# A change to a kernel

A Trainium2 kernel in Tile. Each change is traced through the code before it is run; then its result is given, and at the end why.

## The inputs

From the reference program:

~~~python
kernel_name = 'mk_adj_preln_d2_adj_512_86c548'
def setup_inputs(seed: int = 0):
    np.random.seed(seed)
    _w = jnp.asarray
    def _rec_inputs():
        import jax
        import jax.numpy as jnp
        _gk = jax.random.key(seed)
        x = -0.0003929 + 0.9999 * jax.random.normal(jax.random.fold_in(_gk, 1), (32, 512, 512), jnp.float32)
        _w = (1.0 + jnp.arange(512, dtype=jnp.float32)) ** -0.5
        _w = _w / _w.mean()
        _pij = jnp.clip(0.0078125 * _w[:, None] * _w[None, :], 0.0, 1.0)
        _a = jax.random.uniform(jax.random.fold_in(_gk, 2), (512, 512)) < _pij
        _a = jnp.logical_or(_a, jnp.eye(512, dtype=bool))
        _af = _a.astype(jnp.float32)
        _af = _af * jax.random.uniform(jax.random.fold_in(_gk, 3), (512, 512), jnp.float32, 0.05, 1)
        adj = _af
        return x, adj
    x, adj = _rec_inputs()
    def _L0_gnn_setup():
        import jax, jax.numpy as jnp
        import numpy as np
        B, N, D, O = (8, 4096, 512, 512)
        key = jax.random.key(seed)
        k1, k2, k3, k4 = jax.random.split(key, 4)
        x = jax.random.normal(k1, (B, N, D), dtype=jnp.float32)
        adj = jax.random.uniform(k2, (N, N), dtype=jnp.float32)
        weight = jax.random.normal(k3, (D, O), dtype=jnp.float32) * 0.02
        bias = jax.random.normal(k4, (O,), dtype=jnp.float32) * 0.02
        return {'x': x, 'adj': adj, 'weight': weight, 'bias': bias}
    _L0_gnn_all = _L0_gnn_setup()
    _L0_gnn_in = {k: v for k, v in _L0_gnn_all.items() if k in ('weight', 'bias', )}
    del _L0_gnn_all
    def _L1_gnn_setup():
        import jax, jax.numpy as jnp
        import numpy as np
        B, N, D, H = (4, 2048, 512, 8)
        HD = D // H
        key = jax.random.key(seed)
        ks = jax.random.split(key, 10)
        x = jax.random.normal(ks[0], (B, N, D), dtype=jnp.float32)
        adj = (jax.random.uniform(ks[1], (N, N)) < 0.1).astype(jnp.float32)
        s = 1.0 / np.sqrt(D)
        Wq = jax.random.normal(ks[2], (D, D), dtype=jnp.float32) * s
        Wk = jax.random.normal(ks[3], (D, D), dtype=jnp.float32) * s
        Wv = jax.random.normal(ks[4], (D, D), dtype=jnp.float32) * s
        Wo = jax.random.normal(ks[5], (D, D), dtype=jnp.float32) * s
        bq = jnp.zeros((D,), jnp.float32)
        bk = jnp.zeros((D,), jnp.float32)
        bv = jnp.zeros((D,), jnp.float32)
        bo = jnp.zeros((D,), jnp.float32)
        return {'x': x, 'adj': adj, 'Wq': Wq, 'bq': bq, 'Wk': Wk, 'bk': bk, 'Wv': Wv, 'bv': bv, 'Wo': Wo, 'bo': bo}
    _L1_gnn_all = _L1_gnn_setup()
    _L1_gnn_in = {k: v for k, v in _L1_gnn_all.items() if k in ('Wq', 'bq', 'Wk', 'bk', 'Wv', 'bv', 'Wo', 'bo', )}
    del _L1_gnn_all
    return {
        "x": x,
        "adj": adj,
        "L0_gnn_weight": _L0_gnn_in["weight"],
        "L0_gnn_bias": _L0_gnn_in["bias"],
        "L1_gnn_Wq": _L1_gnn_in["Wq"],
        "L1_gnn_bq": _L1_gnn_in["bq"],
        "L1_gnn_Wk": _L1_gnn_in["Wk"],
        "L1_gnn_bk": _L1_gnn_in["bk"],
        "L1_gnn_Wv": _L1_gnn_in["Wv"],
        "L1_gnn_bv": _L1_gnn_in["bv"],
        "L1_gnn_Wo": _L1_gnn_in["Wo"],
        "L1_gnn_bo": _L1_gnn_in["bo"],
    }
~~~

## The kernel

This version passes the check below. Parts that the changes do not touch are left out, as marked.

~~~python
from contextlib import ExitStack
import concourse.bass as bass
import concourse.tile as tile
from concourse import mybir
from concourse.masks import make_identity
from concourse._compat import with_exitstack
F32 = mybir.dt.float32
I32 = mybir.dt.int32
U32 = mybir.dt.uint32
AF = mybir.ActivationFunctionType
ALU = mybir.AluOpType
AX = mybir.AxisListType
PSUM = bass.MemoryType.PSUM
DRAM = bass.MemoryType.DRAM
P = 128
HD = 64
EPS = 1e-5
NEG = 1e9
R = 3
@with_exitstack
def gnn_two_layers(ctx: ExitStack, tc: tile.TileContext, x, adj, w0, b0, wq, bq, wk, bk, wv, bv, wo, bo, out):
    nc = tc.nc
    B, N, D = x.shape
# ... lines 24 to 112 stand in the diff
        return t[:, 2 * chunks:2 * chunks + 2, cols * half:(cols + 1) * half]
    def sum_a(s, t, i, half=HALF):
        a11, a12, a21, a22 = blk(t, 0, 0, half), blk(t, 1, 0, half), blk(t, 0, 1, half), blk(t, 1, 1, half)
        if i == 0:
            nc.vector.tensor_add(s[:, 0], a21, a22)
        elif i == 1:
            nc.vector.tensor_sub(s[:, 1], s[:, 0], a11)
        elif i == 2:
# ... lines 121 to 134 stand in the diff
                for k in range(2):
                    nc.tensor.matmul(bank[:, m, :], lhs[:, k, m * P:(m + 1) * P], rhs[:, k, :],
                                     start=(first and m == 0 and k == 0), stop=(k == 1), skip_group_check=True)
        u, v, w = None, None, None
        for piece in ("p1", "p5", "u2", "c11", "c22", "c12", "c21"):
            if piece == "p1":
                u = bank = ps_m.tile([P, 2, HALF], F32, name="mm")
                gemm(u, blk(a, 0, 0, half), blk(bt, 0, 0), True)
            elif piece == "p5":
                v = bank = ps_m.tile([P, 2, HALF], F32, name="mm")
                gemm(v, sa[:, 0], sb[:, 0], True)
            elif piece == "u2":
                bank = u
                gemm(u, sa[:, 1], sb[:, 1], False)
            elif piece == "c11":
                w = bank = ps_m.tile([P, 2, HALF], F32, name="mm")
                gemm(w, blk(a, 1, 0, half), blk(bt, 1, 0), True)
            elif piece == "c22":
                bank = u
                gemm(u, sa[:, 2], sb[:, 2], False)
            elif piece == "c12":
                bank = v
                gemm(v, sa[:, 3], blk(bt, 1, 1), False)
            else:
                bank = u
                gemm(u, blk(a, 1, 1, half), sb[:, 3], False)
            meanwhile = yield
            for f in meanwhile or ():
                f()
            take(piece, bank)
    PLACE = {"p1": (0, 0), "p5": (1, 1), "u2": (0, 1), "c11": (0, 0), "c22": (1, 1), "c12": (0, 1), "c21": (1, 0)}
    def take_new(t):
        def take(piece, bank):
            dst = blk(t, *PLACE[piece])
            if piece in ("c11", "c22", "c12"):
                nc.vector.tensor_add(dst, bank, dst)
            else:
                nc.scalar.copy(dst, bank)
        return take
    def take_z(t, b):
        def take(piece, bank):
            i, k = PLACE[piece]
            cols = slice(k * HALF, (k + 1) * HALF)
            dst = t[:, i, cols]
            nc.vector.tensor_add(dst, bank[:, 0, :], dst if piece in ("c11", "c22", "c12") else cvo[:, cols])
            if piece in ("c12", "c21"):
                nc.sync.dma_start(Z[b][i * P:(i + 1) * P, :], t[:, i, :])
        return take
    def take_onto(t):
        def take(piece, bank):
# ... lines 185 to 301 stand in the diff
        if i == 0:
# ... lines 303 to 314 stand in the diff
        nc.sync.dma_start(HS[b].rearrange("(c p) d -> p c d", p=P)[:, c:c + 2, :], H1[b][:, c:c + 2, :])
    def get_h(b):
        HC[b] = work.tile([P, R, D], F32, name="hc")
        for r in range(R):
            nc.gpsimd.indirect_dma_start(
                out=HC[b][:, r, :], out_offset=None, in_=HS[b],
                in_offset=bass.IndirectOffsetOnAxis(ap=listed[:, r:r + 1], axis=0))
    def transpose_h(b, r):
        if r == 0:
            HT[b] = work.tile([P, DC, R * P], F32, name="hT")
        pt = ps_t.tile([P, DC, P], F32, name="pt")
# ... lines 326 to 328 left out
    def hT_sum(b, i):
        if i == 0:
            HTS[b] = work.tile([P, 4, 2, P], F32, name="hTs")
        sum_a(HTS[b], HT[b], i, P)
    def layer1(b):
        Z[b] = dram.tile([R * P, D], F32, name="z")
        zs = work.tile([P, R, D], F32, name="zs")
        bank = ps_m.tile([P, 2, HALF], F32, name="mm")
        flat = bank.rearrange("p a n -> p (a n)")
        for d in range(DC):
            nc.tensor.matmul(flat, HT[b][:, d, 2 * P:3 * P], wvo[:, d, :], start=(d == 0), stop=(d == DC - 1))
            if d % 2 == 1:
                for f in (yield) or ():
                    f()
        nc.vector.tensor_add(zs[:, 2, :], flat, cvo)
        nc.sync.dma_start(Z[b][2 * P:3 * P, :], zs[:, 2, :])
        yield from product(HT[b], HTS[b], wvo, wvo_t, take_z(zs, b), P)
    def finish(b):
        for c in range(C):
            nc.gpsimd.indirect_dma_start(
                out=X[b][:, c, :], out_offset=None, in_=Z[b],
                in_offset=bass.IndirectOffsetOnAxis(ap=place[:, c:c + 1], axis=0), compute_op=ALU.add)
    def store(b):
        for c in range(C):
            nc.sync.dma_start(out[b, c * P:(c + 1) * P, :], X[b][:, c, :])
    def run(steps, work_by_step):
        if steps is None:
            for todo in work_by_step:
                for f in todo:
                    f()
            return
        next(steps)
        for todo in work_by_step:
            try:
# ... lines 363 to 383 stand in the diff
                if 0 <= batch < B:
                    todo[step].append(lambda: f(batch, *args))
            put(b - 2, 1, finish)
            put(b + 2, 2, load_x)
            for i in range(4):
                put(b + 1, i, h0_sum, i)
            for r in range(R):
                put(b - 1, 3 + r, transpose_h, r)
            for step, c in ((4, 0), (5, 1), (9, 2), (10, 3)):
# ... lines 393 to 399 stand in the diff
            put(b, 7, lambda b: halves[1].stats(0))
            put(b, 7, lambda b: halves[0].offset())
            put(b, 8, lambda b: halves[0].relu(0))
            put(b, 8, lambda b: halves[1].stats(1))
            put(b, 8, lambda b: halves[1].power())
            put(b, 9, lambda b: halves[0].relu(1))
            put(b, 9, put_h, 0)
            put(b, 9, lambda b: halves[1].offset())
            put(b, 10, lambda b: halves[1].relu(0))
            put(b, 10, lambda b: halves[1].relu(1))
            put(b, 11, put_h, 2)
            put(b - 2, 12, store)
            put(b, 13, get_h)
            for step, i in ((11, 0), (11, 1), (12, 2), (12, 3)):
# ... lines 414 to 440 stand in the diff
    ps_t = ctx.enter_context(tc.tile_pool(name="ps_t", bufs=2, space=PSUM))
# ... lines 442 to 450 stand in the diff
        return t
    def load_row(v, name):
        t = consts.tile([P, D], F32, name=name)
        nc.gpsimd.dma_start(t, bass.AP(tensor=v.tensor, offset=v.offset, ap=[[0, P], [1, D]]))
        return t
    def load_col(v, name):
        t = consts.tile([P, DC], F32, name=name)
        nc.gpsimd.dma_start(t, v.rearrange("(c p) -> p c", p=P))
# ... lines 459 to 470 stand in the diff
        nc.vector.tensor_scalar(mask[:, c, :], mask[:, c, :], 1.0, NEG, op0=ALU.subtract, op1=ALU.mult)
    def norm_relu(src, dst):
        st = small.tile([P, nc.vector.BN_STATS_DIM], F32, name="st")
        nc.vector.bn_stats(st, src)
        mv = small.tile([P, nc.vector.BN_AGGR_DIM], F32, name="mv")
        nc.vector.bn_aggr(mv, st)
        ve = small.tile([P, 1], F32, name="ve")
        nc.vector.tensor_scalar_add(ve, mv[:, 1:2], EPS)
        rstd = small.tile([P, 1], F32, name="rstd")
        nc.gpsimd.tensor_tensor(rstd, ve, mhalf, ALU.pow)
        nc.vector.tensor_scalar(dst, src, mv[:, 0:1], 0.0, op0=ALU.subtract, op1=ALU.max)
        nc.scalar.activation(dst, dst, AF.Copy, scale=rstd)
# ... lines 483 to 494 stand in the diff
        nc.scalar.copy(YT[b][:, d, :], ps)
    def layer0(b, c):
# ... lines 497 to 509 stand in the diff
        nc.vector.tensor_copy(H1T[b][:, :, c * P:(c + 1) * P], pt)
    def query(b, o):
        if o == 0:
            Q[b] = work.tile([P, DC, N], F32, name="q")
        ps = ps_m.tile([P, N], F32, name="mm")
        for d in range(DC):
            nc.tensor.matmul(ps, wq_s[:, d, o * P:(o + 1) * P], H1T[b][:, d, :], start=(d == 0), stop=(d == DC - 1))
        nc.vector.tensor_scalar(Q[b][:, o, :], ps, bq_c[:, o:o + 1], HD ** -0.5, op0=ALU.add, op1=ALU.mult)
    def key(b, o):
        if o == 0:
            K[b] = work.tile([P, DC, N], F32, name="k")
        ps = ps_m.tile([P, N], F32, name="mm")
# ... lines 522 to 524 left out
    def value(b, c):
        if c == 0:
            V[b] = work.tile([P, C, D], F32, name="v")
        ps = ps_m.tile([P, D], F32, name="mm")
# ... lines 529 to 531 left out
    E, PT = {}, {}
# ... lines 533 to 538 left out
    def scores(g):
        b, p, c0 = where(g)
        tiles = []
        for dc, s in TILES:
            c, rows = c0 + dc, slice(s * HD, (s + 1) * HD)
            ps = ps_s.tile([P, N], F32, name="s")
            nc.tensor.matmul(ps, Q[b][rows, p, c * P:(c + 1) * P], K[b][rows, p, :], start=True, stop=True)
            tiles.append(ps)
        for (dc, s), ps in zip(TILES, tiles):
            e = work.tile([P, N], F32, name="e", bufs=7)
            nc.vector.tensor_add(e, ps, mask[:, c0 + dc, :])
            nmax = small.tile([P, 1], F32, name="nmax")
            nc.vector.tensor_reduce(nmax, e, AX.X, ALU.max, negate=True)
            rs = small.tile([P, 1], F32, name="rs")
            nc.scalar.activation(e, e, AF.Exp, bias=nmax, accum_out=rs)
            ri = small.tile([P, 1], F32, name="ri")
            nc.vector.reciprocal(ri, rs)
            nc.vector.tensor_scalar_mul(e, e, ri)
            E[g, dc, s] = e
    def transpose_p(g, dc, s):
# ... lines 559 to 565 stand in the diff
            nc.tensor.transpose(pt[:, k, :], e[:, k * P:(k + 1) * P], ident)
# ... lines 567 to 573 stand in the diff
                h = 2 * p + s
                nc.tensor.matmul(ps[s * HD:(s + 1) * HD, :], V[b][:, k, h * HD:(h + 1) * HD], PT[b, p, s][:, k, :],
                                 start=(k == 0), stop=(k == C - 1))
        nc.scalar.copy(OT[b][:, p, :], ps)
    def project(b, c):
# ... lines 579 to 586 stand in the diff
            plan.setdefault(divmod(first + i, 4), []).append((piece, ahead, i))
    at(0, aggregate, 1)
    at(4, project, -1)
    at(8, lambda b, i: load_x(b), 2, n=1)
    at(8, layer0, 1)
    at(14, transpose_h, 1)
    at(18, query, 1)
    at(22, key, 1)
    at(26, value, 1)
    at(20, ln0, 2)
# ... lines 597 to 623 left out
def kernel(**inputs):
# ... lines 625 to 631 left out
    for name in _INS:
        a = _np.ascontiguousarray(inputs[name])
        arrays[f"in_{name}_dram"] = a
        args.append(nc.dram_tensor(f"in_{name}_dram", a.shape, _mybir.dt.from_np(a.dtype), kind="ExternalInput").ap())
    for i, (shape, dtype) in enumerate(_OUTS):
        dt = _mybir.dt.from_np(_np.dtype(dtype))
        args.append(nc.dram_tensor(f"out_{i}_dram", shape, dt, kind="ExternalOutput").ap())
# ... lines 639 to 643 left out
~~~

## The check

Each version is built for the chip and then run in the instruction-level simulator with its race detector on. The run must end, and the outputs must be finite and agree with the reference within bounds. A version can fail by a data race, a semaphore race, a deadlock, NaN or inf, wrong values, a read of memory that it has not written, or a refusal by the build. The simulator fills memory that was never written with NaN and refuses most reads of bytes that still belong to an earlier tile. Tile gives a tile its slot at its first write; tiles of one tag take their slots in the order in which the code first writes them, while other ready work may be reordered; a deadlock over slots is found when the kernel is built.

## Change 1, to the kernel above

~~~diff
--- before.py
+++ after.py
@@ -24,89 +24,159 @@
     C = N // P
     DC = D // P
     keep = ctx.enter_context(tc.tile_pool(name="keep", bufs=1))
-    sel = keep.tile([P, C, N], F32, name="sel")
+    def big(name):
+        return keep.tile([P, C, N], F32, name=name)
+    xs, hs = [big(f"x{i}") for i in range(5)], [big(f"h0_{i}") for i in range(2)]
+    adjT, yT, w0_s, sel = big("adjT"), big("yT"), big("w0_s"), big("sel")
+    wv_s, wo_s = xs[3], xs[4]
+    b0_r = keep.tile([P, D], F32, name="b0_r")
     used = keep.tile([P, C], F32, name="used")
     before = keep.tile([P, C], F32, name="before")
+    idx = keep.tile([P, C, 8], U32, name="idx")
     flag = keep.tile([1, 1], I32, name="flag")
-    adjT = keep.tile([P, C, N], F32, name="adjT")
     ident = keep.tile([P, P], F32, name="ident")
     ones = keep.tile([P, P], F32, name="ones")
-    make_identity(nc, ident)
-    nc.gpsimd.memset(ones, 1.0)
-    with ExitStack() as tmp:
+    mhalf = keep.tile([P, C], F32, name="mhalf")
+    kept = dict(xs=xs, hs=hs, adjT=adjT, yT=yT, w0_s=w0_s, sel=sel, wv_s=wv_s, wo_s=wo_s, b0_r=b0_r, used=used,
+                before=before, idx=idx, ident=ident, ones=ones, mhalf=mhalf)
+    with ExitStack() as tmp, tc.manual_schedule():
         look = tmp.enter_context(tc.tile_pool(name="look", bufs=1))
-        ps_l = tmp.enter_context(tc.tile_pool(name="ps_l", bufs=2, space=PSUM))
+        small = tmp.enter_context(tc.tile_pool(name="small0", bufs=4))
+        ps_l = tmp.enter_context(tc.tile_pool(name="ps_l", bufs=1, space=PSUM))
         mask = look.tile([P, C, N], F32, name="mask")
-        nc.sync.dma_start(mask, adj.rearrange("(c p) m -> p c m", p=P))
+        for c in range(C):
+            nc.sync.dma_start(mask[:, c, :], adj[c * P:(c + 1) * P, :])
+            nc.scalar.dma_start(xs[0][:, c, :], x[0, c * P:(c + 1) * P, :])
+        make_identity(nc, ident)
+        nc.gpsimd.memset(ones, 1.0)
+        nc.gpsimd.memset(mhalf, -0.5)
+        wt = [look.tile([P, DC, D], F32, name=f"wt{i}") for i in range(2)]
+        bt = [look.tile([P, DC], F32, name=f"bt{i}") for i in range(2)]
+        for t, v in zip(bt, (bq, bk)):
+            nc.gpsimd.dma_start(t, v.rearrange("(c p) -> p c", p=P))
+        nc.gpsimd.dma_start(b0_r, bass.AP(tensor=b0.tensor, offset=b0.offset, ap=[[0, P], [1, D]]))
+        def load_w(eng, t, w):
+            eng.dma_start(t, w.rearrange("(c p) o -> p c o", p=P))
+        load_w(nc.scalar, wt[0], wq)
+        load_w(nc.sync, wt[1], wk)
+        load_w(nc.scalar, w0_s, w0)
+        if B > 1:
+            load_w(nc.sync, xs[1], x[1])
+        load_w(nc.scalar, wv_s, wv)
+        load_w(nc.sync, wo_s, wo)
+        norms = [Norm(nc, small, mhalf, xs[0], hs[0], [0, 1]), Norm(nc, small, mhalf, xs[0], hs[0], [2, 3])]
+        pts = [ps_l.tile([P, C, P], F32, name=f"pt{m}") for m in range(C)]
+        for c in range(C):
+            for m in range(C):
+                nc.tensor.transpose(pts[m][:, c, :], mask[:, c, m * P:(m + 1) * P], ident)
+            norms[c // 2].stats(c % 2)
+            if c == 1:
+                norms[0].power()
+            if c == 2:
+                norms[0].offset()
+        norms[1].power()
+        for i in range(2):
+            norms[0].relu(i)
+        for m in range(C):
+            eng = (nc.scalar.copy, nc.scalar.copy, nc.vector.tensor_copy, nc.vector.tensor_copy)[m]
+            eng(adjT[:, m, :], pts[m].rearrange("p c q -> p (c q)"))
+        norms[1].offset()
+        for i in range(2):
+            norms[1].relu(i)
         sums = look.tile([P, 4], F32, name="sums")
-        for i, (w, v) in enumerate([(wq, bq), (wk, bk)]):
-            t = look.tile([P, DC, D], F32, name="wt", bufs=2)
-            nc.scalar.dma_start(t, w.rearrange("(c p) o -> p c o", p=P))
-            nc.scalar.activation(t, t, AF.Square, accum_out=sums[:, 2 * i:2 * i + 1])
-            t = look.tile([P, DC], F32, name="bt", bufs=2)
-            nc.gpsimd.dma_start(t, v.rearrange("(c p) -> p c", p=P))
-            nc.scalar.activation(t, t, AF.Square, accum_out=sums[:, 2 * i + 1:2 * i + 2])
-        for m in range(C):
-            pt = ps_l.tile([P, C, P], F32, name="pt")
-            for c in range(C):
-                nc.tensor.transpose(pt[:, c, :], mask[:, c, m * P:(m + 1) * P], ident)
-            nc.scalar.copy(adjT[:, m, :], pt.rearrange("p c q -> p (c q)"))
         top = look.tile([P, C, 8], F32, name="top")
         for c in range(C):
             nc.vector.tensor_scalar(mask[:, c, :], mask[:, c, :], 1.0, NEG, op0=ALU.subtract, op1=ALU.mult)
             nc.vector.max(top[:, c, :], mask[:, c, :])
             nc.vector.tensor_scalar(sel[:, c, :], mask[:, c, :], top[:, c, 0:1], None, op0=ALU.is_equal)
-        picked = ps_l.tile([P, C], F32, name="picked", bufs=1)
-        for m in range(C):
-            for c in range(C):
-                nc.tensor.matmul(picked[:, m:m + 1], sel[:, c, m * P:(m + 1) * P], ones[:, 0:1],
-                                 start=(c == 0), stop=(c == C - 1))
-        nc.vector.tensor_scalar_min(used, picked, 1.0)
-        chunk = ps_l.tile([P, C], F32, name="chunk", bufs=1)
-        nc.tensor.matmul(chunk, ones, used, start=True, stop=True)
-        nc.vector.memset(before[:, 0:1], 0.0)
-        for m in range(1, C):
-            nc.vector.tensor_add(before[:, m:m + 1], before[:, m - 1:m], chunk[:, m - 1:m])
-        rows = look.tile([P, 1], F32, name="rows")
-        nc.vector.tensor_add(rows, before[:, C - 1:C], chunk[:, C - 1:C])
-        nc.vector.tensor_scalar(rows, rows, float(R * P), None, op0=ALU.is_le)
-        total = ps_l.tile([P, 4], F32, name="total", bufs=1)
-        nc.tensor.matmul(total, ones, sums, start=True, stop=True)
-        need = look.tile([P, 1], F32, name="need")
-        nc.vector.tensor_reduce(need, total, AX.X, ALU.add)
-        nc.vector.tensor_scalar(need, need, 130.0, 1000.0, op0=ALU.mult, op1=ALU.add)
+        both = look.tile([P, N], F32, name="both")
+        nc.vector.tensor_add(both, sel[:, 0, :], sel[:, 1, :])
+        for c in range(2, C):
+            nc.vector.tensor_add(both, both, sel[:, c, :])
         gap = look.tile([P, C], F32, name="gap")
         nc.vector.tensor_sub(gap, top[:, :, 0], top[:, :, 1])
         least = look.tile([P, 1], F32, name="least")
         nc.vector.tensor_reduce(least, gap, AX.X, ALU.min)
+        for d in range(DC):
+            ps = ps_l.tile([P, N], F32, name="mm", bufs=2)
+            for m in range(C):
+                nc.tensor.matmul(ps, hs[0][:, m, d * P:(d + 1) * P], adjT[:, m, :], start=(m == 0), stop=(m == C - 1))
+            nc.scalar.copy(yT[:, d, :], ps)
+            if d < 2:
+                nc.scalar.activation(wt[d], wt[d], AF.Square, accum_out=sums[:, 2 * d:2 * d + 1])
+            if d == 2:
+                for i in range(2):
+                    nc.scalar.activation(bt[i], bt[i], AF.Square, accum_out=sums[:, 2 * i + 1:2 * i + 2])
+                few = ps_l.tile([P, 4, C], F32, name="few")
+                for m in range(C):
+                    nc.tensor.matmul(few[:, 0, m:m + 1], both[:, m * P:(m + 1) * P], ones[:, 0:1], start=True, stop=True)
+                nc.vector.tensor_scalar_min(used, few[:, 0, :], 1.0)
+                many = ps_l.tile([P, 4, C], F32, name="many")
+                nc.tensor.matmul(many[:, 0, :], ones, used, start=True, stop=True)
+                nc.tensor.matmul(many[:, 1, :], ones, sums, start=True, stop=True)
+        rows = look.tile([P, 1], F32, name="rows")
+        nc.vector.tensor_reduce(rows, many[:, 0, :], AX.X, ALU.add)
+        nc.vector.tensor_scalar(rows, rows, float(R * P), None, op0=ALU.is_le)
+        need = look.tile([P, 1], F32, name="need")
+        nc.vector.tensor_reduce(need, many[:, 1, :], AX.X, ALU.add)
+        nc.vector.tensor_scalar(need, need, 130.0, 1000.0, op0=ALU.mult, op1=ALU.add)
         sure = look.tile([P, 1], F32, name="sure")
         nc.vector.tensor_tensor(sure, least, need, ALU.is_gt)
         nc.vector.tensor_mul(sure, sure, rows)
-        count = ps_l.tile([1, 1], F32, name="count", bufs=1)
-        nc.tensor.matmul(count, sure, ones[:, 0:1], start=True, stop=True)
-        nc.vector.tensor_copy(flag, count)
+        nc.tensor.matmul(few[0:1, 1, 0:1], sure, ones[:, 0:1], start=True, stop=True)
+        nc.vector.tensor_copy(flag, few[0:1, 1, 0:1])
+        nc.vector.memset(before[:, 0:1], 0.0)
+        for m in range(1, C):
+            nc.vector.tensor_add(before[:, m:m + 1], before[:, m - 1:m], many[:, 0, m - 1:m])
+        for c in range(C):
+            nc.vector.max_index(idx[:, c, :], top[:, c, :], mask[:, c, :])
     single = nc.values_load(flag[0:1, 0:1])
     with tc.If(single > P - 1) as cmp:
-        single_path(tc, x, w0, b0, wv, bv, wo, bo, out, adjT, sel, used, before, ident, ones)
+        single_path(tc, x, bv, bo, out, kept)
     with cmp.Else():
-        general_path(tc, x, adj, w0, b0, wq, bq, wk, bk, wv, bv, wo, bo, out, adjT, sel, ident)
+        general_path(tc, x, adj, wq, bq, wk, bk, bv, bo, out, kept)
+class Norm:
+    def __init__(self, nc, small, mhalf, src, dst, chunks):
+        self.nc, self.small, self.mhalf = nc, small, mhalf
+        self.src, self.dst, self.chunks = src, dst, chunks
+        n = len(chunks)
+        self.mv = small.tile([P, n, nc.vector.BN_AGGR_DIM], F32, name="mv")
+        self.rstd = small.tile([P, n], F32, name="rstd")
+        self.off = small.tile([P, n], F32, name="off")
+    def stats(self, i):
+        st = self.small.tile([P, self.nc.vector.BN_STATS_DIM], F32, name="st")
+        self.nc.vector.bn_stats(st, self.src[:, self.chunks[i], :])
+        self.nc.vector.bn_aggr(self.mv[:, i, :], st)
+    def power(self):
+        n = len(self.chunks)
+        ve = self.small.tile([P, n], F32, name="ve")
+        self.nc.vector.tensor_scalar_add(ve, self.mv[:, :, 1], EPS)
+        self.nc.gpsimd.tensor_tensor(self.rstd, ve, self.mhalf[:, 0:n], ALU.pow)
+    def offset(self):
+        self.nc.vector.scalar_tensor_tensor(self.off, self.mv[:, :, 0], -1.0, self.rstd, op0=ALU.mult, op1=ALU.mult)
+    def relu(self, i):
+        c = self.chunks[i]
+        self.nc.scalar.activation(self.dst[:, c, :], self.src[:, c, :], AF.Relu,
+                                  bias=self.off[:, i:i + 1], scale=self.rstd[:, i:i + 1])
 @with_exitstack
-def single_path(ctx: ExitStack, tc: tile.TileContext, x, w0, b0, wv, bv, wo, bo, out, adjT, sel, used, before,
-                ident, ones):
+def single_path(ctx: ExitStack, tc: tile.TileContext, x, bv, bo, out, kept):
     nc = tc.nc
     B, N, D = x.shape
     C, DC = N // P, D // P
     HALF = N // 2
+    xs, hs, adjT, yT, w0_s, sel, wv_s, wo_s, b0_r, used, before, idx, ident, ones, mhalf = (
+        kept[k] for k in ("xs", "hs", "adjT", "yT", "w0_s", "sel", "wv_s", "wo_s", "b0_r", "used", "before", "idx",
+                          "ident", "ones", "mhalf"))
     consts = ctx.enter_context(tc.tile_pool(name="consts", bufs=1))
-    xpool = ctx.enter_context(tc.tile_pool(name="xpool", bufs=5))
     work = ctx.enter_context(tc.tile_pool(name="work", bufs=1))
     small = ctx.enter_context(tc.tile_pool(name="small", bufs=4))
     ps_m = ctx.enter_context(tc.tile_pool(name="ps_m", bufs=6, space=PSUM))
     ps_t = ctx.enter_context(tc.tile_pool(name="ps_t", bufs=2, space=PSUM))
     dram = ctx.enter_context(tc.tile_pool(name="dram", bufs=3, space=DRAM))
-    X, H0, H0S, YT, H1, HS, HC, HT, HTS, ZS, Z = {}, {}, {}, {}, {}, {}, {}, {}, {}, {}, {}
+    X, H0 = {0: xs[0], 1: xs[1]}, {0: hs[0]}
+    H0S, H1, HS, HC, HT, HTS, Z = {}, {}, {}, {}, {}, {}, {}
     def load_x(b):
-        X[b] = xpool.tile([P, C, D], F32, name="x")
+        X[b] = xs[b % 5]
         for c in range(C):
             nc.sync.dma_start(X[b][:, c, :], x[b, c * P:(c + 1) * P, :])
     def blk(t, chunks, cols, half=HALF):
@@ -121,14 +191,16 @@
             nc.vector.tensor_sub(s[:, 2], a11, a21)
         else:
             nc.vector.tensor_sub(s[:, 3], a12, s[:, 1])
-    def sums_b(eng, t, name):
-        s = consts.tile([P, 4, 2, HALF], F32, name=name)
+    def sum_b(s, t, i):
         b11, b12, b21, b22 = blk(t, 0, 0), blk(t, 0, 1), blk(t, 1, 0), blk(t, 1, 1)
-        eng.tensor_sub(s[:, 0], b12, b11)
-        eng.tensor_sub(s[:, 1], b22, s[:, 0])
-        eng.tensor_sub(s[:, 2], b22, b12)
-        eng.tensor_sub(s[:, 3], b21, s[:, 1])
-        return s
+        if i == 0:
+            nc.vector.tensor_sub(s[:, 0], b12, b11)
+        elif i == 1:
+            nc.vector.tensor_sub(s[:, 1], b22, s[:, 0])
+        elif i == 2:
+            nc.vector.tensor_sub(s[:, 2], b22, b12)
+        else:
+            nc.vector.tensor_sub(s[:, 3], b21, s[:, 1])
     def product(a, sa, bt, sb, take, half=HALF):
         def gemm(bank, lhs, rhs, first):
             for m in range(half // P):
@@ -185,117 +257,84 @@
             dst = blk(t, *PLACE[piece])
             nc.vector.tensor_add(dst, bank, dst)
         return take
-    load_x(0)
-    w0_s = consts.tile([P, DC, D], F32, name="w0_s")
-    nc.sync.dma_start(w0_s, w0.rearrange("(c p) o -> p c o", p=P))
-    b0_r = consts.tile([P, D], F32, name="b0_r")
-    nc.gpsimd.dma_start(b0_r, bass.AP(tensor=b0.tensor, offset=b0.offset, ap=[[0, P], [1, D]]))
-    load_x(1)
-    mhalf = consts.tile([P, C], F32, name="mhalf")
-    nc.gpsimd.memset(mhalf, -0.5)
+    adjT_s, w0_t, wvo_t = (consts.tile([P, 4, 2, HALF], F32, name=n) for n in ("adjT_s", "w0_t", "wvo_t"))
     wvo = consts.tile([P, DC, D], F32, name="wvo")
     cvo = consts.tile([P, D], F32, name="cvo")
+    bv_c = consts.tile([P, DC], F32, name="bv_c")
     listed = consts.tile([P, R], I32, name="listed")
     place = consts.tile([P, C], I32, name="place")
+    pos = consts.tile([P, C], F32, name="pos")
     yTs = sel.rearrange("p c (a n) -> p c a n", a=2)
+    wvT = work.tile([P, DC, D], F32, name="zs")
     def fold_weights():
-        with ExitStack() as tmp:
-            fold = tmp.enter_context(tc.tile_pool(name="fold", bufs=1))
-            wv_s = fold.tile([P, DC, D], F32, name="wv_s")
-            nc.scalar.dma_start(wv_s, wv.rearrange("(c p) o -> p c o", p=P))
-            wo_s = fold.tile([P, DC, D], F32, name="wo_s")
-            nc.scalar.dma_start(wo_s, wo.rearrange("(c p) o -> p c o", p=P))
-            bv_c = fold.tile([P, DC], F32, name="bv_c")
-            nc.gpsimd.dma_start(bv_c, bv.rearrange("(c p) -> p c", p=P))
-            nc.gpsimd.dma_start(cvo, bass.AP(tensor=bo.tensor, offset=bo.offset, ap=[[0, P], [1, D]]))
-            wvT = fold.tile([P, DC, D], F32, name="wvT")
+        for j in range(DC):
+            pt = ps_t.tile([P, DC, P], F32, name="pt")
+            for i in range(DC):
+                nc.tensor.transpose(pt[:, i, :], wv_s[:, i, j * P:(j + 1) * P], ident)
+            nc.scalar.copy(wvT[:, j, :], pt.rearrange("p c q -> p (c q)"))
+            if j % 2 == 1:
+                for f in (yield) or ():
+                    f()
+        for i in range(DC):
+            ps = ps_m.tile([P, D], F32, name="mm")
             for j in range(DC):
-                pt = ps_t.tile([P, DC, P], F32, name="pt")
-                for i in range(DC):
-                    nc.tensor.transpose(pt[:, i, :], wv_s[:, i, j * P:(j + 1) * P], ident)
-                nc.scalar.copy(wvT[:, j, :], pt.rearrange("p c q -> p (c q)"))
-            for i in range(DC):
-                ps = ps_m.tile([P, D], F32, name="mm")
-                for j in range(DC):
-                    nc.tensor.matmul(ps, wvT[:, j, i * P:(i + 1) * P], wo_s[:, j, :], start=(j == 0), stop=(j == DC - 1))
-                nc.scalar.copy(wvo[:, i, :], ps)
-            part = fold.tile([P, D], F32, name="part")
+                nc.tensor.matmul(ps, wvT[:, j, i * P:(i + 1) * P], wo_s[:, j, :], start=(j == 0), stop=(j == DC - 1))
+            for f in (yield) or ():
+                f()
+            nc.scalar.copy(wvo[:, i, :], ps)
+        ps = ps_m.tile([P, D], F32, name="mm")
+        nc.tensor.matmul(ps, ones, part, start=True, stop=True)
+        for f in (yield) or ():
+            f()
+        nc.vector.tensor_add(cvo, ps, cvo)
+    part = work.tile([P, D], F32, name="part")
+    def bias_part(j):
+        if j == 0:
             nc.vector.tensor_scalar_mul(part, wo_s[:, 0, :], bv_c[:, 0:1])
-            for j in range(1, DC):
-                nc.vector.scalar_tensor_tensor(part, wo_s[:, j, :], bv_c[:, j:j + 1], part, op0=ALU.mult, op1=ALU.add)
-            ps = ps_m.tile([P, D], F32, name="mm")
-            nc.tensor.matmul(ps, ones, part, start=True, stop=True)
-            nc.vector.tensor_add(cvo, ps, cvo)
+        else:
+            nc.vector.scalar_tensor_tensor(part, wo_s[:, j, :], bv_c[:, j:j + 1], part, op0=ALU.mult, op1=ALU.add)
+    num = ctx.enter_context(tc.tile_pool(name="num", bufs=1))
+    upper = num.tile([P, P], F32, name="upper")
+    number = num.tile([P, R, P], F32, name="number")
+    row = num.tile([P, C], F32, name="row")
+    hit = num.tile([P, 2, R, P], F32, name="hit")
     def number_rows():
-        with ExitStack() as tmp:
-            num = tmp.enter_context(tc.tile_pool(name="num", bufs=1))
-            upper = num.tile([P, P], F32, name="upper")
-            nc.gpsimd.affine_select(out=upper, in_=ones, compare_op=ALU.is_ge, fill=0.0, base=-1,
-                                    pattern=[[1, P]], channel_multiplier=-1)
-            counts = ps_t.tile([P, DC, P], F32, name="pt")
-            nc.tensor.matmul(counts[:, 0, :], ones, upper, start=True, stop=True)
-            nc.tensor.matmul(counts[:, 1, 0:C], upper, used, start=True, stop=True)
-            nc.tensor.matmul(counts[:, 2, 0:1], upper, ones[:, 0:1], start=True, stop=True)
-            number = num.tile([P, R, P], F32, name="number")
-            for r in range(R):
-                nc.vector.tensor_scalar_add(number[:, r, :], counts[:, 0, :], float(r * P))
-            pos = num.tile([P, C], F32, name="pos")
-            nc.vector.tensor_add(pos, counts[:, 1, 0:C], before)
-            row = num.tile([P, C], F32, name="row")
-            for m in range(C):
-                nc.vector.tensor_scalar_add(row[:, m:m + 1], counts[:, 2, 0:1], float(m * P))
-            hit = num.tile([P, C, R, P], F32, name="hit")
-            for m in range(C):
-                nc.vector.tensor_scalar(hit[:, m], number, pos[:, m:m + 1], used[:, m:m + 1],
-                                        op0=ALU.is_equal, op1=ALU.mult)
-            found = ps_t.tile([P, DC, P], F32, name="pt")
-            for r in range(R):
-                for m in range(C):
-                    nc.tensor.matmul(found[:, 0, r:r + 1], hit[:, m, r, :], row[:, m:m + 1],
-                                     start=(m == 0), stop=(m == C - 1))
-            nc.vector.tensor_copy(listed, found[:, 0, 0:R])
-            spread = ps_t.tile([P, C, P], F32, name="pt")
-            for m in range(C):
-                diag = num.tile([P, P], F32, name="diag", bufs=2)
-                nc.vector.tensor_scalar_mul(diag, ident, pos[:, m:m + 1])
-                nc.tensor.matmul(spread[:, m, :], ones, diag, start=True, stop=True)
-            at = num.tile([P, C], F32, name="at")
-            for c in range(C):
-                nc.vector.tensor_mul(sel[:, c, :], sel[:, c, :], spread.rearrange("p c q -> p (c q)"))
-                nc.vector.tensor_reduce(at[:, c:c + 1], sel[:, c, :], AX.X, ALU.add)
-            nc.vector.tensor_copy(place, at)
-    class Norm:
-        def __init__(self, src, dst, chunks):
-            self.src, self.dst, self.chunks = src, dst, chunks
-            n = len(chunks)
-            self.mv = small.tile([P, n, nc.vector.BN_AGGR_DIM], F32, name="mv")
-            self.rstd = small.tile([P, n], F32, name="rstd")
-            self.off = small.tile([P, n], F32, name="off")
-        def stats(self, i):
-            st = small.tile([P, nc.vector.BN_STATS_DIM], F32, name="st")
-            nc.vector.bn_stats(st, self.src[:, self.chunks[i], :])
-            nc.vector.bn_aggr(self.mv[:, i, :], st)
-        def power(self):
-            n = len(self.chunks)
-            ve = small.tile([P, n], F32, name="ve")
-            nc.vector.tensor_scalar_add(ve, self.mv[:, :, 1], EPS)
-            nc.gpsimd.tensor_tensor(self.rstd, ve, mhalf[:, 0:n], ALU.pow)
-        def offset(self):
-            nc.vector.scalar_tensor_tensor(self.off, self.mv[:, :, 0], -1.0, self.rstd, op0=ALU.mult, op1=ALU.mult)
-        def relu(self, i):
-            c = self.chunks[i]
-            nc.scalar.activation(self.dst[:, c, :], self.src[:, c, :], AF.Relu,
-                                 bias=self.off[:, i:i + 1], scale=self.rstd[:, i:i + 1])
-        def all(self):
-            for i in range(len(self.chunks)):
-                self.stats(i)
-            self.power()
-            self.offset()
-            for i in range(len(self.chunks)):
-                self.relu(i)
+        nc.gpsimd.affine_select(out=upper, in_=ones, compare_op=ALU.is_ge, fill=0.0, base=-1,
+                                pattern=[[1, P]], channel_multiplier=-1)
+        counts = ps_t.tile([P, DC, P], F32, name="pt")
+        nc.tensor.matmul(counts[:, 0, :], ones, upper, start=True, stop=True)
+        nc.tensor.matmul(counts[:, 1, 0:C], upper, used, start=True, stop=True)
+        nc.tensor.matmul(counts[:, 2, 0:1], upper, ones[:, 0:1], start=True, stop=True)
+        for r in range(R):
+            nc.vector.tensor_scalar_add(number[:, r, :], counts[:, 0, :], float(r * P))
+        nc.vector.tensor_add(pos, counts[:, 1, 0:C], before)
+        for m in range(C):
+            nc.vector.tensor_scalar_add(row[:, m:m + 1], counts[:, 2, 0:1], float(m * P))
+        nc.vector.tensor_mul(row, row, used)
+    def list_rows(m):
+        nc.vector.tensor_scalar(hit[:, min(m, 1)], number, pos[:, m:m + 1], row[:, m:m + 1],
+                                op0=ALU.is_equal, op1=ALU.mult)
+        if m > 0:
+            nc.vector.tensor_add(hit[:, 0], hit[:, 0], hit[:, 1])
+    def end_list():
+        found = ps_t.tile([P, DC, P], F32, name="pt")
+        for r in range(R):
+            nc.tensor.matmul(found[:, 0, r:r + 1], hit[:, 0, r, :], ones[:, 0:1], start=True, stop=True)
+        nc.vector.tensor_copy(listed, found[:, 0, 0:R])
+    def places():
+        numbers = num.tile([P, C], I32, name="numbers")
+        nc.vector.tensor_copy(numbers, pos)
+        table = dram.tile([N, 1], I32, name="table", bufs=1)
+        nc.gpsimd.dma_start(table.rearrange("(c p) o -> p (c o)", p=P), numbers)
+        for c in range(C):
+            nc.gpsimd.indirect_dma_start(
+                out=place[:, c:c + 1], out_offset=None, in_=table,
+                in_offset=bass.IndirectOffsetOnAxis(ap=idx[:, c, 0:1], axis=0))
+    def norm(src, dst, chunks):
+        return Norm(nc, small, mhalf, src, dst, chunks)
     def ln0(b):
-        H0[b] = work.tile([P, C, D], F32, name="h0", bufs=2)
-        return Norm(X[b], H0[b], range(C))
+        H0[b] = hs[b % 2]
+        return norm(X[b], H0[b], range(C))
     def add_b0(b, c):
         nc.vector.tensor_add(X[b][:, c, :], X[b][:, c, :], b0_r)
     def h0_sum(b, i):
@@ -303,12 +342,19 @@
             H0S[b] = work.tile([P, 4, 2, HALF], F32, name="h0s")
         sum_a(H0S[b], H0[b], i)
     def yT_sum(b, i):
-        sum_a(yTs, YT[b], i)
+        sum_a(yTs, yT, i)
     def aggregate(b):
-        YT[b] = work.tile([P, DC, N], F32, name="yT")
-        return product(H0[b], H0S[b], adjT, adjT_s, take_new(YT[b]))
+        return product(H0[b], H0S[b], adjT, adjT_s, take_new(yT))
     def layer0(b):
-        return product(YT[b], yTs, w0_s, w0_t, take_onto(X[b]))
+        return product(yT, yTs, w0_s, w0_t, take_onto(X[b]))
+    def layer0_rows(b):
+        for c in range(C):
+            bank = ps_m.tile([P, D], F32, name="mm")
+            for d in range(DC):
+                nc.tensor.matmul(bank, yT[:, d, c * P:(c + 1) * P], w0_s[:, d, :], start=(d == 0), stop=(d == DC - 1))
+            for f in (yield) or ():
+                f()
+            nc.vector.tensor_add(X[b][:, c, :], bank, X[b][:, c, :])
     def put_h(b, c):
         if c == 0:
             HS[b] = dram.tile([N, D], F32, name="hs")
@@ -363,21 +409,9 @@
                 steps.send(todo)
             except StopIteration:
                 return
-    adjT_s = sums_b(nc.vector, adjT, "adjT_s")
-    ln0(0).all()
-    for i in range(4):
-        h0_sum(0, i)
-        add_b0(0, i)
-    w0_t = sums_b(nc.vector, w0_s, "w0_t")
-    run(aggregate(0), [()] * 7)
-    number_rows()
-    for i in range(4):
-        yT_sum(0, i)
-    fold_weights()
-    wvo_t = sums_b(nc.vector, wvo, "wvo_t")
-    if B > 1:
-        ln0(1).all()
     with tc.manual_schedule():
+        nc.gpsimd.dma_start(bv_c, bv.rearrange("(c p) -> p c", p=P))
+        nc.gpsimd.dma_start(cvo, bass.AP(tensor=bo.tensor, offset=bo.offset, ap=[[0, P], [1, D]]))
         for b in range(B + 2):
             todo = [[] for _ in range(23)]
             def put(batch, step, f, *args):
@@ -393,7 +427,7 @@
                 put(b + 1, step, add_b0, c)
             if b < B:
                 H1[b] = work.tile([P, C, D], F32, name="h1")
-                halves = [Norm(X[b], H1[b], [0, 1]), Norm(X[b], H1[b], [2, 3])]
+                halves = [norm(X[b], H1[b], [0, 1]), norm(X[b], H1[b], [2, 3])]
             put(b, 6, lambda b: halves[0].stats(0))
             put(b, 6, lambda b: halves[0].stats(1))
             put(b, 6, lambda b: halves[0].power())
@@ -414,27 +448,58 @@
                 put(b - 1, step, hT_sum, i)
             for step, i in ((14, 0), (15, 1), (18, 2), (20, 3)):
                 put(b + 1, step, yT_sum, i)
-            norm = []
-            put(b + 2, 13, lambda b: norm.append(ln0(b)))
+            ahead = []
+            put(b + 2, 13, lambda b: ahead.append(ln0(b)))
             for step, c in ((13, 0), (14, 1), (15, 2), (16, 3)):
-                put(b + 2, step, lambda b, c: norm[0].stats(c), c)
-            put(b + 2, 17, lambda b: norm[0].power())
-            put(b + 2, 18, lambda b: norm[0].offset())
+                put(b + 2, step, lambda b, c: ahead[0].stats(c), c)
+            put(b + 2, 17, lambda b: ahead[0].power())
+            put(b + 2, 18, lambda b: ahead[0].offset())
             for step, c in ((18, 0), (19, 1), (20, 2), (21, 3)):
-                put(b + 2, step, lambda b, c: norm[0].relu(c), c)
-            run(layer0(b) if b < B else None, todo[0:7])
+                put(b + 2, step, lambda b, c: ahead[0].relu(c), c)
+            if b == 0:
+                first = [ln0(1)] if B > 1 else []
+                for c in range(C):
+                    put(0, c, add_b0, c)
+                for step, i in ((0, 0), (0, 1), (0, 2), (1, 3)):
+                    put(0, step, lambda b, i: sum_b(adjT_s, adjT, i), i)
+                for step, c in ((1, 0), (1, 1), (2, 2), (2, 3)):
+                    put(1, step, lambda b, c: first[0].stats(c), c)
+                put(1, 2, lambda b: first[0].power())
+                put(1, 3, lambda b: first[0].offset())
+                for c in range(C):
+                    put(1, 3, lambda b, c: first[0].relu(c), c)
+                todo[3] += todo[4] + todo[5] + todo[6]
+                put(0, 9, lambda b: number_rows())
+                for m in range(C):
+                    put(0, 10 + m, lambda b, m: list_rows(m), m)
+                put(0, 13, lambda b: end_list())
+                put(0, 14, lambda b: places())
+                for step, i in ((15, 0), (16, 1), (16, 2), (17, 3)):
+                    put(0, step, lambda b, i: sum_b(w0_t, w0_s, i), i)
+                for j in range(DC):
+                    put(0, 17 + j // 2, lambda b, j: bias_part(j), j)
+                todo[20] += todo[21] + todo[22]
+                run(layer0_rows(0), todo[0:4])
+            else:
+                run(layer0(b) if b < B else None, todo[0:7])
             run(aggregate(b + 1) if b + 1 < B else None, todo[7:14])
-            run(layer1(b - 1) if 0 <= b - 1 < B else None, todo[14:23])
+            if b == 0:
+                run(fold_weights(), todo[14:21])
+                for i in range(4):
+                    sum_b(wvo_t, wvo, i)
+            else:
+                run(layer1(b - 1) if b - 1 < B else None, todo[14:23])
 @with_exitstack
-def general_path(ctx: ExitStack, tc: tile.TileContext, x, adj, w0, b0, wq, bq, wk, bk, wv, bv, wo, bo, out, adjT, mask, ident):
+def general_path(ctx: ExitStack, tc: tile.TileContext, x, adj, wq, bq, wk, bk, bv, bo, out, kept):
     nc = tc.nc
     B, N, D = x.shape
     H = D // HD
     C = N // P
     DC = D // P
     assert N == 512 and D == 512 and DC == H // 2
+    xs, hs, adjT, yT, w0_s, mask, wv_s, wo_s, b0_r, ident = (
+        kept[k] for k in ("xs", "hs", "adjT", "yT", "w0_s", "sel", "wv_s", "wo_s", "b0_r", "ident"))
     consts = ctx.enter_context(tc.tile_pool(name="consts", bufs=1))
-    xpool = ctx.enter_context(tc.tile_pool(name="xpool", bufs=3 * C))
     work = ctx.enter_context(tc.tile_pool(name="work", bufs=2))
     small = ctx.enter_context(tc.tile_pool(name="small", bufs=5))
     ps_s = ctx.enter_context(tc.tile_pool(name="ps_s", bufs=4, space=PSUM))
@@ -442,9 +507,9 @@
     ps_m = ctx.enter_context(tc.tile_pool(name="ps_m", bufs=2, space=PSUM))
     X = {}
     def load_x(b):
-        for c in range(C):
-            X[b, c] = xpool.tile([P, D], F32, name="x")
-            nc.sync.dma_start(X[b, c], x[b, c * P:(c + 1) * P, :])
+        X[b] = xs[b % 3]
+        for c in range(C):
+            nc.sync.dma_start(X[b][:, c, :], x[b, c * P:(c + 1) * P, :])
     def load_w(w, name):
         t = consts.tile([P, DC, D], F32, name=name)
         nc.sync.dma_start(t, w.rearrange("(c p) o -> p c o", p=P))
@@ -459,12 +524,9 @@
         return t
     load_x(0)
     nc.scalar.dma_start(mask, adj.rearrange("(c p) m -> p c m", p=P))
-    b0_r = load_row(b0, "b0_r")
-    w0_s = load_w(w0, "w0_s")
     wq_s, bq_c = load_w(wq, "wq_s"), load_col(bq, "bq_c")
     wk_s, bk_c = load_w(wk, "wk_s"), load_col(bk, "bk_c")
-    wv_s, bv_r = load_w(wv, "wv_s"), load_row(bv, "bv_r")
-    wo_s, bo_r = load_w(wo, "wo_s"), load_row(bo, "bo_r")
+    bv_r, bo_r = load_row(bv, "bv_r"), load_row(bo, "bo_r")
     mhalf = consts.tile([P, 1], F32, name="mhalf")
     nc.gpsimd.memset(mhalf, -0.5)
     for c in range(C):
@@ -483,12 +545,12 @@
     H0, YT, H1, H1T, Q, K, V, OT = {}, {}, {}, {}, {}, {}, {}, {}
     def ln0(b, c):
         if c == 0:
-            H0[b] = work.tile([P, C, D], F32, name="h0", bufs=1)
-        norm_relu(X[b, c], H0[b][:, c, :])
-        nc.gpsimd.tensor_add(X[b, c], X[b, c], b0_r)
+            H0[b] = hs[0]
+        norm_relu(X[b][:, c, :], H0[b][:, c, :])
+        nc.gpsimd.tensor_add(X[b][:, c, :], X[b][:, c, :], b0_r)
     def aggregate(b, d):
         if d == 0:
-            YT[b] = work.tile([P, DC, N], F32, name="yT", tag="yh", bufs=1)
+            YT[b] = hs[1]
         ps = ps_m.tile([P, N], F32, name="mm")
         for m in range(C):
             nc.tensor.matmul(ps, H0[b][:, m, d * P:(d + 1) * P], adjT[:, m, :], start=(m == 0), stop=(m == C - 1))
@@ -497,13 +559,13 @@
         ps = ps_m.tile([P, D], F32, name="mm")
         for d in range(DC):
             nc.tensor.matmul(ps, YT[b][:, d, c * P:(c + 1) * P], w0_s[:, d, :], start=(d == 0), stop=(d == DC - 1))
-        nc.vector.tensor_add(X[b, c], ps, X[b, c])
+        nc.vector.tensor_add(X[b][:, c, :], ps, X[b][:, c, :])
         H1[b, c] = work.tile([P, D], F32, name="h1", bufs=C)
-        norm_relu(X[b, c], H1[b, c])
-        nc.gpsimd.tensor_add(X[b, c], X[b, c], bo_r)
+        norm_relu(X[b][:, c, :], H1[b, c])
+        nc.gpsimd.tensor_add(X[b][:, c, :], X[b][:, c, :], bo_r)
     def transpose_h(b, c):
         if c == 0:
-            H1T[b] = work.tile([P, DC, N], F32, name="h1T", tag="yh", bufs=1)
+            H1T[b] = hs[1]
         pt = ps_t.tile([P, DC, P], F32, name="pt")
         for d in range(DC):
             nc.tensor.transpose(pt[:, d, :], H1[b, c][:, d * P:(d + 1) * P], ident)
@@ -559,7 +621,7 @@
         b, p, c0 = where(g)
         c = c0 + dc
         if c == 0:
-            PT[b, p, s] = work.tile([P, C, N], F32, name="pT", bufs=3)
+            PT[b, p, s] = work.tile([P, C, N], F32, name="pT", bufs=2)
         e = E.pop((g, dc, s))
         pt = ps_t.tile([P, C, P], F32, name="pt")
         for k in range(C):
@@ -567,7 +629,7 @@
         nc.scalar.copy(PT[b, p, s][:, :, c * P:(c + 1) * P], pt)
     def attend(b, p):
         if p == 0:
-            OT[b] = work.tile([P, DC, N], F32, name="oT", bufs=1)
+            OT[b] = yT
         ps = ps_m.tile([P, N], F32, name="mm")
         for k in range(C):
             for s in range(2):
@@ -579,8 +641,8 @@
         ps = ps_m.tile([P, D], F32, name="mm")
         for d in range(DC):
             nc.tensor.matmul(ps, OT[b][:, d, c * P:(c + 1) * P], wo_s[:, d, :], start=(d == 0), stop=(d == DC - 1))
-        nc.vector.tensor_add(X[b, c], ps, X[b, c])
-        nc.sync.dma_start(out[b, c * P:(c + 1) * P, :], X[b, c])
+        nc.vector.tensor_add(X[b][:, c, :], ps, X[b][:, c, :])
+        nc.sync.dma_start(out[b, c * P:(c + 1) * P, :], X[b][:, c, :])
     plan = {}
     def at(first, piece, ahead, n=4):
         for i in range(n):
~~~

### Trace

1. The diff in order.
 - `keep` takes `xs` (5), `hs` (2), `adjT`, `yT`, `w0_s` and `sel`, at 8 KiB each, plus `b0_r`, `idx` and `mhalf`. `wv_s` and `wo_s` alias `xs[3]` and `xs[4]`.
 - The look section becomes one `manual_schedule` block that also does norm 0 into `hs[0]`, the transposes into `adjT`, and the batch 0 aggregate into `yT`. Its PSUM tags are `pt0..3`, `mm`, `few` and `many`.
 - `Norm` moves to module level.
 - `sums_b` becomes `sum_b`. `fold_weights` becomes a generator, with `wvT` under the name `zs`.
 - `number_rows` splits into `list_rows`, `end_list` and `places`, the last through a DRAM `table` and `idx`.
 - The prologue before the batch loop goes away. Much of its work is put into the step lists of b = 0, and `layer0_rows` is new.
 - `general_path` uses the kept tiles, and `pT` drops from 3 bufs to 2.

2. PSUM and SBUF in the look section. `pt0..pt3` take 4 banks, `mm` 2, `few` and `many` 1 each, so 8 in all. Single-path SBUF per partition is about 91 KiB kept, 34 KiB consts, 42 KiB work and 5 KiB num, near 172 KiB. That lies well under the roughly 208 KiB that the Trainium skill's SBUF page gives as usable.

3. `few` and `many` each hold several one-shot matmuls in one bank, all with `start=True, stop=True`. Does a second start spoil an earlier result? The skill's PSUM page says that `first_mm` clears the bits over the bank and not the data. None of these results is accumulated onto again, so `many[:, 0]` keeps its values when `many[:, 1]` is written. `sums` columns 0 and 2 are written at d = 0 and 1, and columns 1 and 3 at d = 2, all ahead of the matmul that reads `sums`.

4. Row listing. In `number_rows`, `row` is multiplied by `used`, so an unused row adds 0 although its `pos` equals the next rank. `list_rows(0)` writes `hit[:, 0]`; m = 1..3 write `hit[:, 1]` and add it. A matmul with `ones` sums the partitions, and each rank has one non-zero term at most, so the sum is exact. `place` is `table[idx]`, with table row c*128+p holding `pos[p, c]`; this is the rank of the chosen column. The arithmetic agrees with the old form.

5. Step counts of the generators. `layer0_rows` yields 4 times for `todo[0:4]`, and `todo[3]` takes in steps 4 to 6. `aggregate(1)` yields 7 times for `todo[7:14]`. `fold_weights` yields 2 + 4 + 1 = 7 times for `todo[14:21]`, and `todo[20]` takes in 21 and 22. Nothing is dropped.

6. Who writes `H0[1]` before its first read? The removed prologue ran `if B > 1: ln0(1).all()` ahead of the loop, which wrote every chunk of `H0[1]`. Now `first = [ln0(1)] if B > 1 else []` only sets `H0[1] = hs[1]` and makes a Norm; `ln0` itself writes no chunk. The writes come from `put(1, 3, lambda b, c: first[0].relu(c), c)`, at step 3.

7. The readers of `H0[1]` at b = 0. The unchanged lines `for i in range(4):` and `put(b + 1, i, h0_sum, i)` give batch 1 at steps 0, 1, 2 and 3. B = 32, so the test `0 <= batch < B` holds. `todo[0]` begins with `h0_sum(1, 0)`, which calls `sum_a`, whose i = 0 branch issues `nc.vector.tensor_add(s[:, 0], a21, a22)`. With `t = H0[1] = hs[1]`, `a21` and `a22` are views of `hs[1]`.

8. Can the order be rescued by the way the lists run? `put` appends, `run` sends one list per step, and `layer0_rows` executes `for f in (yield) or (): f()` in list order. Step 0 therefore executes before step 3. Within step 3, `h0_sum(1, 3)` was also appended before the relu entries. A dependency tracker can order only a read after writes that precede it in the code; here the relu would become the later writer. The whole loop also sits under `tc.manual_schedule()`.

9. Could any earlier instruction have filled `hs[1]`? The look section's norms both name `hs[0]` as destination. The DMA loads go to `xs[0]`, `xs[1]`, `w0_s`, `wv_s` and `wo_s`. `general_path` writes `hs[1]`, but in the Else branch. So in the single path no line has written `hs[1]` when `h0_sum(1, 0)` reads it, and all four sums precede the relu of their batch. The bytes are either unwritten or a tile with no slot yet.

10. The same question for `listed`. `put(b, 13, get_h)` stands above the `if b == 0` block, while `put(0, 13, lambda b: end_list())` is appended inside that block. `todo[13]` thus runs `get_h(0)` first, and its indirect DMA takes offsets from `listed[:, r:r + 1]` before `nc.vector.tensor_copy(listed, ...)` is issued. The old prologue called `number_rows()` before the loop. This is a second read ahead of its only write, and the row offsets would be filler.

11. Other places, briefly. `load_x(3)` into `xs[3]` is issued at b = 1 and `load_x(4)` into `xs[4]` at b = 2, after `fold_weights` has read both aliases at b = 0. `sum_b(w0_t, ...)` at steps 15 to 17 precedes `layer0(1)`, and `wvo_t` precedes `layer1(0)`. The general path's large buffers fall from about 205 KiB to 197 KiB. Whether two `pT` slots suffice there depends on the order in lines 597 to 623, which are left out.

12. Weighing. The first fault met is at step 0 of b = 0: `h0_sum(1, 0)` reads `hs[1]` before any write. It is fixed by program order and does not depend on timing; `get_h(0)` on `listed` is a second fault of the same kind. The forecast is a refusal or stop over a read of memory never written, ahead of any NaN reaching an output.

Verdict before the run: it reads memory that it has not written, or goes out of bounds (chance of passing: 4 in 100).

### Result

The version read memory that it had not written, or went out of bounds.

~~~text
RuntimeError: Attempt to read data for sbuf tensor h0_1_64 (id: 12) accessed memory that's uninitialized
~~~

## Trying a fix

Steps 7 to 9 found it: `h0_1_64` is `hs[1]`, read by `h0_sum(1, 0)` before any `first[0].relu(c)`. At b = 0 the four sums must follow the four relus. Step 10's slip needs `get_h(0)` after `end_list()`; later batches keep their steps.

~~~diff
--- before.py
+++ after.py
@@ -421,5 +421,6 @@
             put(b + 2, 2, load_x)
             for i in range(4):
-                put(b + 1, i, h0_sum, i)
+                if b > 0:
+                    put(b + 1, i, h0_sum, i)
             for r in range(R):
                 put(b - 1, 3 + r, transpose_h, r)
@@ -444,5 +445,5 @@
             put(b, 11, put_h, 2)
             put(b - 2, 12, store)
-            put(b, 13, get_h)
+            put(b, 13 if b > 0 else 14, get_h)
             for step, i in ((11, 0), (11, 1), (12, 2), (12, 3)):
                 put(b - 1, step, hT_sum, i)
@@ -469,4 +470,6 @@
                 for c in range(C):
                     put(1, 3, lambda b, c: first[0].relu(c), c)
+                for i in range(4):
+                    put(1, 3, h0_sum, i)
                 todo[3] += todo[4] + todo[5] + todo[6]
                 put(0, 9, lambda b: number_rows())
~~~

`todo[3]` now holds all four relus, then all four sums, and runs before `aggregate(1)` reads `H0S[1]`. `get_h(0)` at step 14 follows the write of `listed` and still precedes `transpose_h(0, r)` at b = 1. No tile is added and both generators' step counts stay. The remaining risk is a hidden fault in `places` or its DRAM `table`, which the first stop kept from running; the printed order there looks complete. Chance of passing: 85 in 100.

The patched version passed the check.

The run confirms the order for both tiles together; neither the move of the sums nor the move of `get_h(0)` was tested alone, and the patched version was not run on a chip. The moved calls touch the lists of three generators at b = 0, not two: `layer0_rows(0)`, `aggregate(1)` and `fold_weights()`. The step count of each stays. The patch cures the fault. It gives up spreading batch 1's sums over steps 0 to 3: all four now wait for the last relu in `todo[3]`. `get_h(0)` starts one step later; appending it after `end_list()` at step 13 would also do.

## Why change 1 failed

The deciding rule comes from the check's statement: memory never written may as a rule not be read. Before the change, `ln0(1).all()` ahead of the batch loop protected the sums, and `number_rows()` there protected `get_h(0)`.

A chip would be harmed too, by the code: the sums of batch 1 would be formed from whatever SBUF held and enter `aggregate(1)` (not run).

The trace in hindsight. The forecast was right. Steps 6 to 9 decided it.

Step 9's list of DMA loads is incomplete: it leaves out, among others, those into `mask`, `wt`, `bt` and `b0_r`. None of them goes to `hs[1]`, so its conclusion stands.

Step 10's second fault was not reached by the first run; the patched version does not have it, since `get_h(0)` goes to step 14. Step 11's `pT` doubt rested on left-out lines; the patched version keeps two slots and settles it for the build.

To carry over. When a prologue is folded into the step lists of a first iteration, check each unchanged `put` of that iteration against the new step of the writer it used to inherit, including the order inside one list.
